# A change to a kernel

A Trainium2 kernel in raw Bass. Each change is traced through the code before it is run; then its result is given, and at the end why.

## The inputs

From the reference program:

~~~python
kernel_name = 'mk_metaformer_d2_conv_nchw512_r2_2c0a2f'
~~~

The reference program's inputs, by name, type and shape:

~~~text
x: float32 [4, 256, 32, 32]
L0_conv_norm_g: float32 [256]
L0_conv_norm_b: float32 [256]
L0_conv_in_proj_w: float32 [256, 64]
L0_conv_conv_w: float32 [128, 4]
L0_conv_conv_b: float32 [128]
L0_conv_x_proj_w: float32 [36, 128]
L0_conv_dt_proj_w: float32 [128, 4]
L0_conv_dt_proj_b: float32 [128]
L0_conv_A_log: float32 [128, 16]
L0_conv_D_param: float32 [128]
L0_conv_out_proj_w: float32 [64, 128]
L0_conv_proj_w: float32 [256, 256]
L0_conv_proj_b: float32 [256]
L0_conv_skip_scale: float32 [1]
L0_ffn_kernel: float32 [256, 256]
L0_ffn_bias: float32 [256]
L0_ffn_input_scale: float32 [1]
L0_ffn_kernel_scale: float32 [1]
L0_ffn_output_grad_scale: float32 [1]
L1_conv_gn_gamma: float32 [256]
L1_conv_gn_beta: float32 [256]
L1_conv_wq: float32 [256, 256]
L1_conv_bq: float32 [256]
L1_conv_wk: float32 [256, 256]
L1_conv_bk: float32 [256]
L1_conv_wv: float32 [256, 256]
L1_conv_bv: float32 [256]
L1_conv_wp: float32 [256, 256]
L1_conv_bp: float32 [256]
L1_ffn_gate_w: float32 [8, 256]
L1_ffn_w1: float32 [8, 1024, 256]
L1_ffn_b1: float32 [8, 1024]
L1_ffn_w2: float32 [8, 256, 1024]
L1_ffn_b2: float32 [8, 256]
~~~

## The kernel

This version passes the check below. Parts that the changes do not touch are left out, as marked.

~~~python
import math
from collections import namedtuple
from contextlib import ExitStack
import concourse.bass as bass
from concourse import mybir
F32 = mybir.dt.float32
BF16 = mybir.dt.bfloat16
U32 = mybir.dt.uint32
ALU = mybir.AluOpType
ACT = mybir.ActivationFunctionType
AX_X = mybir.AxisListType.X
P = 128
B, C, L = 4, 256, 1024
CT = C // P
NH = 2
HL = L // NH
NC = 4
DM = C // NC
DI = 128
NS = 16
# ... lines 21 to 27 left out
NB = L // P
E = 8
HID = 1024
# ... lines 31 to 39 left out
SERIES_TOP = ((LOG_CUBIC[0] * LOG_SERIES + LOG_CUBIC[1]) * LOG_SERIES + LOG_CUBIC[2]) * LOG_SERIES
LOG_SCALE = 1.0 / (1.0 + LOG_SERIES)
# ... lines 42 to 47 stand in the diff
TOK = B * L
# ... lines 49 to 55 stand in the diff
    return i % NS in TURNED_DRIVES[i // NS]
def turned_drives(i):
# ... lines 58 to 88 left out
ROUTING_CONSTANTS = (("iota_e", [P, NG_, E]), ("iota_p", [P, P]), ("iota_u", [P, UNITS]), ("token", [P, 2, NG_, 2]),
                     ("empty", [P, NT]), ("before", [P, P]))
# ... lines 91 to 97 stand in the diff
        def sem(name):
            return ctx.enter_context(nc.semaphore(name))
# ... lines 100 to 112 left out
        psum = ctx.enter_context(nc.psum_tensor("psum", [P, 8, 512], F32))
        ident = sb("ident", [P, P])
# ... lines 115 to 117 left out
        proj_w = sb("proj_w", [P, CT, C])
# ... lines 119 to 160 left out
        dt_w = shared(DI)
# ... lines 162 to 176 left out
        XC = shared(NC, L)
# ... lines 178 to 186 left out
        X = shared(NB, C)
# ... lines 188 to 230 left out
        decays = [psum[:, 2 * k:2 * k + 2, :].rearrange("p h n -> p (h n)") for k in range(2)]
        op = psum[:, 2:4, :]
# ... lines 233 to 239 stand in the diff
        fold_dve = sem("fold_dve"); fold_pe = sem("fold_pe")
# ... lines 241 to 243 left out
        xi_ready = sem("xi_ready"); xc_done = sem("xc_done"); z_ready = sem("z_ready"); sz_done = sem("sz_done")
        dtp_ready = sem("dtp_ready"); bcp_ready = sem("bcp_ready")
        sp_abs = sem("sp_abs"); sp_exp = sem("sp_exp"); sp_ln = sem("sp_ln"); sp_log = sem("sp_log"); sp_relu = sem("sp_relu"); sp_sq = sem("sp_sq"); sp_step = sem("sp_step")
# ... lines 247 to 258 left out
        val_done = sem("val_done"); q_step = sem("q_step"); qt_ready = sem("qt_ready"); qc_done = sem("qc_done")
# ... lines 260 to 265 left out
        qk_rows_ready = sem("qk_rows_ready"); qk_rows_done = sem("qk_rows_done")
# ... lines 267 to 273 stand in the diff
        first_loads = [
            (ident[:, :], t["c_ident"]), (cols[:, :], t["cols"]), (in_w[0:DM, :], t["in_wT"]), (in_w[DM:P, :], t["in_wT"]),
# ... lines 276 to 288 left out
        def _(sp):
# ... lines 290 to 293 left out
            def store_x3(b):
                sp.wait_ge(x3_done, (b + 1) * 4)
                sp.dma_start(out[0:TOK, :].rearrange("(b n p) c -> b p n c", n=NB, p=P)[b], X2[:, :, :]).then_inc(stored, 16)
            def store_tm(b):
                sp.wait_ge(tm_done, (b + 1) * NB)
                sp.dma_start(xm_rows.rearrange("(b n p) c -> b p n c", n=NB, p=P)[b], TM).then_inc(stored, 16)
            def store_bc(b):
                sp.wait_ge(brow_ready, b + 1)
                sp.dma_start(bc_rows[bass.ds(b, 1)].rearrange("o n l -> (o n) l"), BCF).then_inc(brow_stored, 16)
# ... lines 303 to 308 left out
            def load_b(b, i):
# ... lines 310 to 318 left out
                sp.dma_start(B_REP[k], row.broadcast_to((P, L))).then_inc(b_loaded[k], 16)
            def load_c(b, i):
# ... lines 321 to 326 left out
                sp.dma_start(c_rep(q), row.broadcast_to((P, L))).then_inc(c_loaded_rows[q % 2], 16)
# ... lines 328 to 332 left out
            for name, _ in ROUTING_CONSTANTS:
                sp.dma_start(routing[name][:], t["c_" + name]).then_inc(c_loaded, 16)
# ... lines 335 to 349 left out
            with sp.Fori(1, B) as b:
# ... lines 351 to 358 left out
                for i in range(4, NI + 2):
# ... lines 360 to 363 left out
                    if i == NEXT_AT:
                        sp.wait_ge(stored, b * 32)
# ... lines 366 to 376 left out
            sp.wait_ge(ym_done, B * NC)
# ... lines 378 to 381 left out
            sp.wait_ge(x1_done, B * NB)
            sp.dma_start(W2[:, E - 1, :, :], t["w2T"][E - 1]).then_inc(experts_loaded, 16)
# ... lines 384 to 390 stand in the diff
        def _(pe):
            def mm(o, lhsT, rhs, start, stop, **k):
                return nc.tensor.matmul(o, lhsT, rhs, start=start, stop=stop, **k)
            def turn(o, src):
                return nc.tensor.transpose(o, src, ident[:, :])
            def xhat_turn(b, c):
                pe.wait_ge(xhat_done, b * NB + NB)
                for n in range(NB):
# ... lines 399 to 405 stand in the diff
                for k in range(TAPS):
                    o = PAD - TAPS + 1 + k + h * HL
                    for u in range(2):
                        q = slice(DM * u, DM * u + DM)
                        i = mm(psum[:, 4 + 2 * u + h, :], conv_in_w[q, k, :], XN[q, j, o:o + HL], k == 0,
                               k == TAPS - 1)
                        if k == TAPS - 1:
                            i.then_inc(xi_ready, 1)
            def dt_linear(b, c):
                pe.wait_ge(xc_done, (b * NC + c // 2 * 2) * NH + (4 if c else 3))
# ... lines 416 to 423 stand in the diff
                               skip_group_check=True)
                i.then_inc(bcp_ready, 1)
            def bc_minus(b, q):
                pe.wait_ge(bc_part, b * 3 + q + 1)
                pe.wait_ge(brow_ready, b + 1)
                for h in range(NH):
                    i = mm(psum[:, 6 + h, :], minus_b[:, :], BC_PARTS[q][:, h * HL:(h + 1) * HL], False, q == 1,
                           skip_group_check=True)
                i.then_inc(bc_rest, 1)
            def bc_turn(b):
                pe.wait_ge(sp_relu, (b + 1) * NC)
                pe.wait_ge(brow_ready, b + 1)
                for n in range(NB):
                    i = turn(psum[:, 4 + n // 4, (n % 4) * P:(n % 4 + 1) * P], BCF[:, n * P:(n + 1) * P])
                i.then_inc(tok_turned, 1)
            def z_pair(b, j):
# ... lines 440 to 442 left out
                for h in range(NH):
                    if j:
                        pe.wait_ge(sz_done, b * NC * NH + 2 * h + 2)
# ... lines 446 to 493 left out
            def ffn(p, h):
                pe.wait_ge(qc_done, p * 2 + h + 1)
                for k in (2 * h, 2 * h + 1):
                    for n in (2 * k, 2 * k + 1):
                        at = psum[:, k, (n % 2) * C:(n % 2 + 1) * C]
# ... lines 499 to 521 left out
            def group_var(p):
                pe.wait_ge(g_step, p * 5 + 2)
                pe.wait_ge(gram_done, p * 3 + 3)
                mm(psum[:, 0, 0:2], group_w[:, :], g_sq, True, True).then_inc(g_var_ready, 1)
# ... lines 526 to 546 left out
            def attend(p):
# ... lines 548 to 559 left out
                mm(psum[:, 0, 0:C], ones_row, bp_row, False, True).then_inc(fb_ready, 1)
            def out_linear(p, ks):
                pe.wait_ge(f_done, p * 4 + 4)
                for k in ks:
                    bank = PO_BANKS[k]
# ... lines 565 to 570 left out
                    i.then_inc(po_ready, 1)
            def tm_turn(p, h):
                pe.wait_ge(x3_done, p * 4 + (2 + 2 * h))
# ... lines 574 to 577 left out
            def gate(p):
                for h in range(NH):
                    pe.wait_ge(xmt_done, p * 2 + h + 1)
# ... lines 581 to 585 left out
            def start(b):
# ... lines 587 to 615 stand in the diff
                ffn(p, 0)
                q_turn(p, 1)
                if go_on:
# ... lines 619 to 643 left out
                if go_on:
                    z_pair(b, 0)
                tm_turn(p, 0)
# ... lines 647 to 652 stand in the diff
                def read_done(i):
# ... lines 654 to 732 left out
            mm(psum[:, 3, 0:DI], xproj_dt[:, :], dtw[:, :], True, True).then_inc(prep_pe, 1)
# ... lines 734 to 740 left out
        def _(act):
# ... lines 742 to 769 left out
            def silu_x(b, j):
                for h in range(NH):
                    for u in range(2):
# ... lines 773 to 781 stand in the diff
            def bc_part_of(b, q):
                if q:
                    act.wait_ge(bc_rest, b * 2 + q)
                nc.scalar.activation(halves(BC_PARTS[q]), psum[:, 6:8, :], ACT.Copy).then_inc(bc_part, 1)
            def read_bc(b):
                act.wait_ge(bcp_ready, b + 1)
                nc.scalar.activation(halves(BCF), psum[:, 6:8, :], ACT.Copy).then_inc(brow_ready, 1)
                bc_part_of(b, 0)
            def bc_tokens(b):
                act.wait_ge(tok_turned, b * (NC + 1) + 1)
                at = psum[:, 4:6, :].rearrange("p g (n c k) -> p (g n) c k", n=4, c=NC)[:, :, :, 0:NS]
                nc.scalar.activation(B_TOK, at, ACT.Copy).then_inc(tok_copied, 1)
            def exp_of(b, c):
                n = b * NC + c
                e = DT[:, c, :]
                act.wait_ge(sp_abs, n + 1)
                nc.scalar.activation(e, e, ACT.Exp, scale=-1.0).then_inc(sp_exp, 1)
                act.wait_ge(sp_exp, n + 1)
                nc.scalar.activation(log_tile(c), e, ACT.Ln, scale=LOG_SCALE, bias=log_shift[:, :]).then_inc(sp_log, 1)
            def logs_of(b, c):
                n = b * NC + c
                if c >= 2:
                    act.wait_ge(sp_step, b * (NC * SP_STEPS) + ((c - 1) * SP_STEPS))
                nc.scalar.activation(square_tile(c), DT[:, c, :], ACT.Square, scale=SERIES_SCALE,
                                     bias=series_shift[:, :]).then_inc(sp_sq, 1)
                act.wait_ge(sp_log, n + 1)
                nc.scalar.activation(log_tile(c), log_tile(c), ACT.Relu).then_inc(sp_ln, 1)
            def silu_z(b, j):
# ... lines 810 to 813 left out
                for h in range(NH):
                    for u in range(2):
                        act.wait_ge(z_ready, (b * NC + 2 * j) * NH + 2 * h + u + 1)
# ... lines 817 to 830 left out
            def token_norm(k, p, h, dst, src, signal):
                act.wait_ge(rs_done[k], p * NRS[k] + (h + 1) * (NRS[k] // 2))
                for n in range(4 * h, 4 * h + 4):
                    nc.scalar.activation(dst[:, n, 0:C], src[:, n, :], ACT.Identity, scale=token_rs[:, k, n:n + 1],
                                         bias=token_nb[:, k, n:n + 1]).then_inc(signal, 1)
# ... lines 836 to 840 left out
            def q_copy(p, h):
                act.wait_ge(qt_ready, p * 2 + h + 1)
                nc.scalar.activation(QBC[:, :, h * HL:(h + 1) * HL], psum[:, 2 * h:2 * h + 2, :], ACT.Copy).then_inc(qc_done, 1)
# ... lines 844 to 873 left out
            def tm_copy(p, h):
                act.wait_ge(tm_turned, p * 2 + h + 1)
                nc.scalar.activation(XMT[:, :, h * HL:(h + 1) * HL], psum[:, TM_BANKS[h]:TM_BANKS[h] + 2, :],
                                     ACT.Copy).then_inc(xmt_done, 1)
            def start(b):
# ... lines 879 to 882 left out
                    first_square(b, n)
# ... lines 884 to 914 stand in the diff
                    affine(b, 0)
                    affine(b, 1)
                for h in range(NH):
                    token_sqrt(0, p, h, eps5[:, :])
                for h in range(NH):
                    token_sqrt(1, p, h, scal[:, 7:8])
                    token_norm(1, p, h, VAL, X1, val_done)
                if go_on:
                    silu_x(b, 0)
# ... lines 924 to 933 stand in the diff
                nc.scalar.preload_act_table_set(EXP_LN)
                if go_on:
                    exp_of(b, 0)
# ... lines 937 to 943 left out
                hc_copy(p, 1)
# ... lines 945 to 954 stand in the diff
                    for c in range(2, NC):
                        exp_of(b, c)
# ... lines 957 to 970 left out
            def scans(b, after):
                def decay(i):
                    c, s = i // NS, i % NS
                    if i == 0 and after:
                        act.wait_ge(xmt_done, b * 2)
# ... lines 976 to 991 left out
                def scale_blocks(i):
# ... lines 993 to 996 left out
                    done = sum(n for at, n in behind.items() if at < i)
# ... lines 998 to 1007 left out
                for i in range(NI):
# ... lines 1009 to 1023 left out
                        first_square(b + 1, n)
                    if k == 2 and n == 0:
# ... lines 1026 to 1031 stand in the diff
            scans(0, False)
            with act.Fori(1, B) as b:
# ... lines 1034 to 1037 left out
        def _(pool):
# ... lines 1039 to 1044 left out
            def steps_of_dt(b, c):
                pool.wait_ge(sp_relu, b * NC + c + 1)
                pool.wait_ge(sp_step, b * (NC * SP_STEPS) + (c * SP_STEPS + SP_STEPS))
                nc.gpsimd.tensor_tensor(DT[:, c, :], DTX[:, c, :], log_tile(c), ALU.add).then_inc(dt_done, 1)
                pool.wait_ge(xc_done, b * (NC * NH) + (c * NH + (NH if c % 2 else NH + 1)))
                pool.wait_ge(dt_done, b * NC + (c + 1))
                nc.gpsimd.tensor_tensor(DTX[:, c, :], DT[:, c, :], XC[:, c, :], ALU.mult).then_inc(dtx_done, 1)
# ... lines 1052 to 1113 left out
        def _(dve):
# ... lines 1115 to 1135 left out
            def log1p(b, c):
                n = b * NC + c
                t, log = square_tile(c), log_tile(c)
                dve.wait_ge(sp_sq, n + 1)
                v.scalar_tensor_tensor(t, t, SERIES_REST, DT[:, c, :], ALU.add, ALU.mult).then_inc(sp_step, 1)
                dve.wait_ge(sp_step, n * SP_STEPS + 1)
                dve.wait_ge(sp_ln, n + 1)
                v.scalar_tensor_tensor(log, t, SERIES_TOP, log, ALU.min, ALU.add).then_inc(sp_step, 1)
                dve.wait_ge(sp_step, n * SP_STEPS + 2)
# ... lines 1145 to 1152 left out
            def rstd(k, p, h):
                m = slice(4 * h, 4 * h + 4)
                done = p * NRS[k] + h * (NRS[k] // 2)
# ... lines 1156 to 1192 left out
            def quantize(p, h):
                m = slice(4 * h, 4 * h + 4)
                val, mag = VAL[:, m, :], MAG[:, m, :]
                done = [p * 10 + 5 * h, 0]
                def step(i):
                    done[1] += 1
                    i.then_inc(q_step, 1)
                    dve.wait_ge(q_step, done[0] + done[1])
# ... lines 1201 to 1277 left out
            def out_weight(p):
                for c in range(CT):
                    dve.wait_ge(f_ready, p * 2 + c + 1)
                    at, off = slice(c * P, c * P + P), slice((1 - c) * P, (1 - c) * P + P)
# ... lines 1282 to 1320 left out
            def route(p):
# ... lines 1322 to 1324 left out
            def between(p, b):
                go_on = b is not None
# ... lines 1327 to 1347 left out
            def scans(b):
# ... lines 1349 to 1374 left out
                def last_chunk():
                    c, p0 = NC - 1, DM * ((NC - 1) % 2)
                    for h in range(NH):
                        at = slice(h * HL, (h + 1) * HL)
# ... lines 1379 to 1385 left out
                    for h in range(NH):
                        at = slice(h * HL, (h + 1) * HL)
# ... lines 1388 to 1453 left out
            for c in range(CT):
                fold(v.tensor_copy(NBR[:, c, :], NBB[:, c:c + 1].broadcast_to((P, P))))
            assert folds[0] == FOLD_NBR
# ... lines 1457 to 1462 stand in the diff
            assert folds[0] == FOLD_WG
# ... lines 1464 to 1468 left out
            fold(v.tensor_tensor(proj_w[:, :, :], proj_w[:, :, :], psum[:, 2, 0:C].unsqueeze(1).broadcast_to((P, CT, C)),
                                 ALU.subtract))
# ... lines 1471 to 1477 stand in the diff
                between(b - 1, b)
                scans(b)
            between(B - 1, None)
PREP_EPS, PREP_DVE, PREP_ALL = 6, 11, 11 + 3 + 2 + 6 + 5 + 1
# ... lines 1482 to 1486 left out
PO_BANKS = (2, 3, 1, 0)
TM_BANKS = (2, 0)
NRS = (2, 4, 4)
def lay_out(inp):
# ... lines 1491 to 1542 left out
    a["c_iota_u"] = np.ascontiguousarray(np.broadcast_to(first, (P, UNITS)))
    blocks = P * np.arange(NG_, dtype=np.float32)[None, :] + TOK * np.arange(1, 3, dtype=np.float32)[:, None]
    a["c_token"] = np.ascontiguousarray(np.stack([np.broadcast_to(blocks, (P, 2, NG_)),
# ... lines 1546 to 1552 stand in the diff
        def sem(name):
            return ctx.enter_context(nc.semaphore(name))
        psum = ctx.enter_context(nc.psum_tensor("psum_moe", [P, 8, 512], F32))
        iota_e, iota_p, iota_u, token, empty, before = (routing[name] for name, _ in ROUTING_CONSTANTS)
        ident = sb("m_ident", [P, P])
        b1 = sb("b1", [P, E, HB])
        b2 = sb("b2", [P, E, C])
        ones = sb("ones", [P, P])
# ... lines 1561 to 1573 stand in the diff
        STARTS = sb("starts", [P, 2, E])
        TEC = sb("tec", [P, UNITS, 2 * E])
        TEF = sb("tef", [P, UNITS])
        TEI = sb("tei", [P, UNITS], U32)
        TE = sb("te", [P, UNITS], mybir.dt.int32)
        ROWF = sb("rowf", [P, NT])
        EMPTY = sb("empty_row", [P, NT])
        ROW, TAB, GIX, SCAT = (sb(n, [P, NT], U32) for n in ("row", "tab", "gix", "scat"))
# ... lines 1582 to 1593 stand in the diff
        route = sem("route"); route_exp = sem("route_exp"); rank_ready = sem("rank_ready")
        onehot_ready = sem("onehot_ready"); onehot_used = sem("onehot_used"); onehot_tile = sem("onehot_tile")
        tab_step = sem("tab_step"); tab_done = sem("tab_done")
        gates_turned = sem("gates_turned"); gates_copied = sem("gates_copied"); gates_stored = sem("gates_stored")
# ... lines 1598 to 1602 left out
        C_ALL = 16 * len(consts)
        def width(u):
            return 2 if not isinstance(u, int) or u < PAIRS else 1
        def first_tile(u):
            return 2 * u if not isinstance(u, int) or u < PAIRS else u + PAIRS
# ... lines 1608 to 1612 left out
        def _(sp):
            for d, s in consts:
                sp.dma_start(d, s).then_inc(c_loaded, 16)
            sp.wait_ge(gates_copied, 1)
            sp.dma_start(gate_rows.rearrange("(a p) o -> a (p o)", p=P), P21T[:, :]).then_inc(gates_stored, 16)
            sp.wait_ge(gates_stored, 16)
            sp.wait_ge(added, NT * 16)
        @block.gpsimd
        def _(pool):
            def gather(tile):
                k = slots(tile)
                if tile >= 4:
                    pool.wait_ge(t1_ready, (tile // 2 if tile < 2 * PAIRS else tile - PAIRS) - 1)
                pool.indirect_dma_start(XG[:, k, :], None, xm_rows,
                                        bass.IndirectOffsetOnAxis(ap=TAB[:, tile:tile + 1], axis=0)).then_inc(xg_ready[k], 16)
            def gather_gate(tile):
                pool.indirect_dma_start(PS[:, tile:tile + 1], None, gate_rows,
                                        bass.IndirectOffsetOnAxis(ap=GIX[:, tile:tile + 1], axis=0)).then_inc(
                                            gate_there[slots(tile)], 16)
            def scatter_add(tile):
                pool.wait_ge(y_done, tile + 1)
                if tile:
# ... lines 1635 to 1676 stand in the diff
                if not isinstance(u, int) or u >= 2:
                    pe.wait_ge(xgt_done, u - 1)
                for j in range(width(u)):
# ... lines 1680 to 1683 left out
            def up(u, k):
                w = width(u) * P
                pe.wait_ge(w1_copied, u + 1)
                pe.wait_ge(xgt_done, u + 1)
                for h in range(NH):
                    if not isinstance(u, int) or u:
                        pe.wait_ge(gelu_done, u * 2 + (h - 1))
                    for q in range(4):
                        for c in range(CT):
                            m = mm(psum[:, 2 * h + q // 2, (q % 2) * 2 * P:(q % 2) * 2 * P + w],
                                   W1S[:, k, c, (4 * h + q) * P:(4 * h + q + 1) * P], XGT[:, k, c, 0:w],
                                   c == 0, c == CT - 1)
                    m.then_inc(m1_ready, 1)
            def down(u, k):
                e = pe.value_load(TE[0:1, bass.ds(u, 1)], min_val=0, max_val=E - 1)
                if not isinstance(u, int) or u:
                    pe.wait_ge(y_biased, first_tile(u))
                pe.wait_ge(gelu_done, u * 2 + 2)
                for j in range(width(u)):
                    for q in range(HB):
# ... lines 1704 to 1714 stand in the diff
                down(u - 1, (k + 1) % 2)
# ... lines 1716 to 1725 left out
            down(UNITS - 1, (UNITS - 1) % 2)
        @block.scalar
# ... lines 1728 to 1733 stand in the diff
                w = width(u) * P
                e = act.value_load(TE[0:1, bass.ds(u, 1)], min_val=0, max_val=E - 1)
                if not isinstance(u, int) or u >= 2:
                    act.wait_ge(m2_ready, first_tile(u - 1) if isinstance(u, int) else u * 2 - 2)
# ... lines 1738 to 1752 left out
        def _(dve):
            v = nc.vector
            done = [0]
            def step(i):
                done[0] += 1
                i.then_inc(route, 1)
                dve.wait_ge(route, done[0])
# ... lines 1760 to 1773 left out
            step(v.scalar_tensor_tensor(LG2[:, :, :], OH1[:, :, :], -3.0e38, logits[:, :, :], ALU.mult, ALU.add))
            best(LG2[:, :, :], M2[:, :], OH2[:, :, :])
            step(v.tensor_tensor(DIF[:, :], M2[:, :], M1[:, :], ALU.subtract))
# ... lines 1777 to 1782 stand in the diff
            def flat(x):
# ... lines 1784 to 1808 left out
            for j, oh in enumerate((OH1, OH2)):
                step(v.tensor_tensor(EQ[:, :, :], oh[:, :, :], POS[:, :, :], ALU.mult))
                step(v.tensor_reduce(SLF[:, :], EQ[:, :, :], AX_X, ALU.add))
                step(v.tensor_copy(SLOT[:, j, :], SLF[:, :]))
            step(v.tensor_scalar(LO_I[:, :, :], SLOT[:, :, :], P - 1, None, ALU.bitwise_and))
# ... lines 1814 to 1847 stand in the diff
                table[0] += 1
# ... lines 1849 to 1852 left out
            v.tensor_scalar(TAB[:, :], ROW[:, :], TOK - 1, None, ALU.bitwise_and).then_inc(tab_done, 1)
            dve.wait_ge(tab_done, 1)
            v.tensor_scalar(GIX[:, :], ROW[:, :], 2 * TOK - 1, None, ALU.bitwise_and)
            table_step(v.tensor_copy(ROWF[:, :], ROW[:, :]))
# ... lines 1857 to 1862 stand in the diff
                v.tensor_copy(XGT[:, k, :, 0:w], psum[:, 6 + k, :].rearrange("p (c m) -> p c m", c=CT)[:, :, 0:w]).then_inc(xgt_done, 1)
            def copy_weights(u, k):
                e = dve.value_load(TE[0:1, bass.ds(u, 1)], min_val=0, max_val=E - 1)
                if not isinstance(u, int) or u >= 2:
                    dve.wait_ge(m1_ready, u * 2 - 2)
                v.tensor_copy(W1S[:, k, :, :].unsqueeze(1), W1[:, bass.ds(e, 1), :, :]).then_inc(w1_copied, 1)
            def result(u, j, there, free):
# ... lines 1870 to 1877 left out
                dve.wait_ge(gate_there[there[1]], there[2])
# ... lines 1879 to 1885 stand in the diff
            rows_turned(2, 0)
# ... lines 1887 to 1906 left out
def kernel(**inputs):
# ... lines 1908 to 1914 left out
    xm_rows = nc.dram_tensor("xm_rows", (B * L, C), F32).ap()
    gate_rows = nc.dram_tensor("gate_rows", (2 * TOK, 1), F32).ap()
    bc_rows = nc.dram_tensor("bc_rows", (B, P, L), F32).ap()
    with ExitStack() as ctx:
# ... lines 1919 to 1926 stand in the diff
~~~

## The check

Each version is built for the chip and then run in the instruction-level simulator with its race detector on. The run must end, and the outputs must be finite and agree with the reference within bounds. A version can fail by a data race, a semaphore race, a deadlock, NaN or inf, wrong values, a read of memory that it has not written, or a refusal by the build. The simulator fills memory that was never written with NaN and refuses most reads of bytes that still belong to an earlier tile. The race detector takes semaphore waits and drains, with what follows from them, as order. Queue order serves between TensorE's matmuls and transposes, except in the row-tile case below; on another engine it does not order a compute instruction's write after an earlier compute instruction's read, whatever the distance. It also counts as data races, when nothing orders them, two engines on one PSUM bank and 32-partition quadrant, reads included; two matmuls from different row tiles of one tiling mode into one bank and quadrant; and two Pool instructions in which different Q7 cores both read or both write the same 16 partitions, the cores being counted from each operand's start partition. A wait on an engine's compute instruction covers its earlier compute instructions. Most reads of SBUF or PSUM bytes last written under another tensor's name are refused, padding included.

## Change 1, to the kernel above

~~~diff
--- before.py
+++ after.py
@@ -42,6 +42,8 @@
 SP_STEPS = 2
 EXP_LN = "natural_log_exp_and_others"
 SQRT = "sqrt_and_others"
+SILU = "silu_and_others"
+GELU = "gelu_and_others"
 ROUND_AT = 1.5 * 2.0 ** 20
 NG_ = B * NB
 NT = 2 * B * L // P + E - 1
@@ -49,7 +51,7 @@
 PAIRS = 32
 UNITS = PAIRS + NT - 2 * PAIRS
 OUT_ROWS = TOK + 2 * P
-R_DIF, R_CHOSEN, R_ALL = 14, 15, 56
+R_DIF, R_CHOSEN, R_PLACES, R_ALL = 14, 15, 51, 58
 def on_pool(i):
     return i % NS in POOL_READS[i // NS]
 def is_turned(i):
@@ -91,7 +93,7 @@
 def expert_weights(experts):
     return (experts[:, 0:E * CT * HID].rearrange("p (e c h) -> p e c h", e=E, c=CT),
             experts[:, E * CT * HID:EXPERT_FLOATS].rearrange("p (e k c) -> p e k c", e=E, k=HB))
-def build_front(nc, t, out, xm_rows, bc_rows, logits, routing, experts):
+def build_front(nc, t, out, xm_rows, bc_rows, logits, routing, experts, stored):
     with ExitStack() as ctx:
         def sb(name, shape, dt=F32):
             return ctx.enter_context(nc.sbuf_tensor(f"{name}_sb", shape, dt))
@@ -233,7 +235,7 @@
         crep = psum[:, 4:6, :]
         ysum = psum[:, 6:8, :]
         TURNED = (4, 6)
-        DT_BANK = (4, 6, 6, 4)
+        DT_BANK, FIRST_DT_BANK = (4, 6, 6, 4), (4, 6, 4, 4)
         S_BANKS = (2, 3)
         w_first = sem("w_first"); w_rest = sem("w_rest"); c_loaded = sem("c_loaded"); experts_loaded = sem("experts_loaded")
         prep_dve = sem("prep_dve"); prep_act = sem("prep_act"); prep_pe = sem("prep_pe")
@@ -267,7 +269,7 @@
         sc_ready = sem("sc_ready"); sm_step = sem("sm_step"); sm_exp = sem("sm_exp"); sm_rec = sem("sm_rec")
         att_done = sem("att_done"); pa_ready = sem("pa_ready"); pa_done = sem("pa_done")
         f_ready = sem("f_ready"); f_done = sem("f_done"); fb_ready = sem("fb_ready"); fb_sum = sem("fb_sum"); fb_done = sem("fb_done")
-        po_ready = sem("po_ready"); x3_done = sem("x3_done"); stored = sem("stored")
+        po_ready = sem("po_ready"); x3_done = sem("x3_done")
         tm_done = sem("tm_done"); log_done = sem("log_done"); tm_turned = sem("tm_turned"); xmt_done = sem("xmt_done")
         gate_ready = sem("gate_ready"); gate_done = sem("gate_done")
         block = ctx.enter_context(nc.Block())
@@ -384,7 +386,6 @@
             store_x3(B - 1)
             store_tm(B - 1)
             sp.wait_ge(experts_loaded, 2 * E * 16)
-            sp.wait_ge(stored, B * 32)
             sp.wait_ge(next_loaded, (B + 1) * 16)
             sp.wait_ge(c_loaded, 16 * len(ROUTING_CONSTANTS))
         @block.tensor
@@ -399,7 +400,9 @@
                     i = turn(psum[:, TURNED[c] + n // 4, (n % 4) * P:(n % 4 + 1) * P], X2[:, n, c * P:(c + 1) * P])
                 i.then_inc(xh_turned, 1)
             def conv_pair(b, j, h):
-                if j:
+                if j and isinstance(b, int):
+                    pe.wait_ge(xc_done, b * NC * NH + 2 * h + 2)
+                elif j:
                     pe.wait_ge(sp_relu, b * NC + 2)
                 else:
                     pe.wait_ge(x_aff, b * CT + CT)
@@ -416,8 +419,17 @@
                 for h in range(NH):
                     i = mm(psum[:, DT_BANK[c] + h, :], dt_w[:, :], XC[:, c, h * HL:(h + 1) * HL], True, True)
                 i.then_inc(dtp_ready, 1)
+            def first_dt_linear(b, c):
+                if c < 2:
+                    pe.wait_ge(xc_done, (b * NC + 2) * NH + (3 + c))
+                else:
+                    pe.wait_ge(sp_relu, b * NC + (1 if c == 2 else 3))
+                bank = FIRST_DT_BANK[c]
+                for h in range(NH):
+                    i = mm(psum[:, bank + h, :], dt_w[:, :], XC[:, c, h * HL:(h + 1) * HL], True, True)
+                i.then_inc(dtp_ready, 1)
             def bc_linear(b):
-                pe.wait_ge(sp_relu, b * NC + 3)
+                pe.wait_ge(sp_relu, b * NC + (2 if isinstance(b, int) else 3))
                 for h in range(NH):
                     for c in range(NC):
                         i = mm(psum[32 * c:32 * c + 32, 6 + h, :], bc_w[:, :], XC[:, c, h * HL:(h + 1) * HL], True, False,
@@ -587,29 +599,35 @@
                 xhat_turn(b, 0)
                 xhat_turn(b, 1)
                 pe.wait_ge(prep_dve, PREP_DVE)
-                conv_pair(b, 0, 0)
-                conv_pair(b, 0, 1)
-                dt_linear(b, 0)
-                dt_linear(b, 1)
+                for j in range(2):
+                    conv_pair(b, j, 0)
+                    conv_pair(b, j, 1)
+                first_dt_linear(b, 0)
+                first_dt_linear(b, 1)
+                first_dt_linear(b, 2)
+                bc_linear(b)
+                first_dt_linear(b, 3)
+                bc_minus(b, 0)
+                bc_turn(b)
                 fold_weights()
-                conv_pair(b, 1, 0)
-                conv_pair(b, 1, 1)
+                bc_minus(b, 1)
                 fold_mean()
-                dt_linear(b, 2)
-                dt_linear(b, 3)
-                bc_linear(b)
-                bc_turn(b)
-                bc_minus(b, 0)
-                bc_minus(b, 1)
                 z_pair(b, 0)
                 z_pair(b, 1)
                 pe.wait_ge(fold_dve, FOLD_DVE)
+            def keep_warm(signal, counts, columns):
+                for k in counts:
+                    pe.wait_ge(signal, k)
+                    mm(psum[:, 7, 0:columns], ident[:, :], proj_w[:, 0, 0:columns], True, True)
             def between(p, b):
                 go_on = b is not None
                 proj(p)
                 if go_on:
                     conv_pair(b, 0, 0)
                     conv_pair(b, 0, 1)
+                if not go_on:
+                    keep_warm(val_done, [p * NB + n + 1 for n in range(4)], P)
+                    keep_warm(q_step, [p * 10 + n + 1 for n in range(4)], C)
                 q_turn(p, 0)
                 if go_on:
                     dt_linear(b, 0)
@@ -647,6 +665,8 @@
                 tm_turn(p, 1)
                 if go_on:
                     z_pair(b, 1)
+                else:
+                    keep_warm(xmt_done, [p * 2 + 1] * 4, P)
                 gate(p)
             def scans(b):
                 pe.wait_ge(sz_done, (b + 1) * NC * NH)
@@ -773,9 +793,9 @@
                         act.wait_ge(xi_ready, (b * NC + 2 * j) * NH + 2 * h + u + 1)
                         nc.scalar.activation(XC[:, 2 * j + u, h * HL:(h + 1) * HL], psum[:, 4 + 2 * u + h, :], ACT.Silu,
                                              bias=dcols[:, 0:1]).then_inc(xc_done, 1)
-            def read_dt(b, c):
+            def read_dt(b, c, banks):
                 n = b * NC + c
-                at = psum[:, DT_BANK[c]:DT_BANK[c] + 2, :]
+                at = psum[:, banks[c]:banks[c] + 2, :]
                 act.wait_ge(dtp_ready, n + 1)
                 nc.scalar.activation(halves(DT[:, c, :]), at, ACT.Abs, bias=dcols[:, 1:2]).then_inc(sp_abs, 1)
                 nc.scalar.activation(halves(DTX[:, c, :]), at, ACT.Relu, bias=dcols[:, 1:2]).then_inc(sp_relu, 1)
@@ -884,31 +904,31 @@
                 first_std(b)
                 for n in range(NB):
                     first_norm(b, n)
+                nc.scalar.preload_act_table_set(SILU)
                 act.wait_ge(w_first, W_FIRST)
                 affine(b, 0)
                 affine(b, 1)
+                silu_x(b, 0)
+                silu_x(b, 1)
+                for c in range(NC - 1):
+                    read_dt(b, c, FIRST_DT_BANK)
+                read_bc(b)
+                read_dt(b, NC - 1, FIRST_DT_BANK)
+                nc.scalar.preload_act_table_set(EXP_LN)
                 act.wait_ge(w_rest, W_REST)
                 nc.scalar.activation(a_neg[:, :], alog[:, :], ACT.Exp).then_inc(prep_act, 1)
-                silu_x(b, 0)
-                read_dt(b, 0)
-                read_dt(b, 1)
-                nc.scalar.preload_act_table_set(EXP_LN)
-                for c in range(2):
+                for c in range(NC):
                     exp_of(b, c)
+                    if c == 0:
+                        act.wait_ge(prep_dve, PREP_ALL)
+                        bc_tokens(b)
+                    if c < 2:
+                        bc_part_of(b, c + 1)
                     logs_of(b, c)
-                silu_x(b, 1)
-                read_dt(b, 2)
-                read_dt(b, 3)
-                read_bc(b)
-                nc.scalar.preload_act_table_set(EXP_LN)
-                for c in range(2, NC):
-                    exp_of(b, c)
-                    logs_of(b, c)
-                    if c == 2:
-                        bc_tokens(b)
-                    bc_part_of(b, c - 1)
+                nc.scalar.preload_act_table_set(SILU)
                 silu_z(b, 0)
                 silu_z(b, 1)
+                nc.scalar.preload_act_table_set(EXP_LN)
             def between(p, b):
                 go_on = b is not None
                 if go_on:
@@ -924,10 +944,10 @@
                 q_copy(p, 0)
                 nc.scalar.preload_act_table_set(SQRT)
                 if go_on:
-                    read_dt(b, 0)
+                    read_dt(b, 0, DT_BANK)
                 q_copy(p, 1)
                 if go_on:
-                    read_dt(b, 1)
+                    read_dt(b, 1, DT_BANK)
                 for h in range(NH):
                     token_sqrt(2, p, h, eps6[:, :])
                     token_norm(2, p, h, XT, X2, h_done)
@@ -945,10 +965,10 @@
                 scores(p)
                 if go_on:
                     logs_of(b, 1)
-                    read_dt(b, 2)
+                    read_dt(b, 2, DT_BANK)
                 softmax(p)
                 if go_on:
-                    read_dt(b, 3)
+                    read_dt(b, 3, DT_BANK)
                 attend(p)
                 if go_on:
                     read_bc(b)
@@ -1026,6 +1046,7 @@
                         first_std(b + 1)
                     if k == 3:
                         first_norm(b + 1, n)
+            nc.scalar.preload_act_table_set(SQRT)
             act.wait_ge(prep_dve, PREP_EPS)
             start(0)
             act.wait_ge(prep_dve, PREP_ALL)
@@ -1457,6 +1478,7 @@
             dve.wait_ge(prep_act, 1)
             prep(v.tensor_scalar(a_neg[:, :], a_neg[:, :], -1.0, None, ALU.mult))
             assert steps[0] == PREP_ALL
+            log1p(0, 0)
             dve.wait_ge(fold_pe, 1)
             fold(v.tensor_tensor(CB[:, :], psum[:, 2, 0:C], CB[:, :], ALU.add))
             fold(v.tensor_tensor(proj_w[:, :, :], proj_w[:, :, :], NG.unsqueeze(2).broadcast_to((P, CT, C)), ALU.mult))
@@ -1471,7 +1493,7 @@
             fold(v.tensor_tensor(gate_w[:, :, :], gate_w[:, :, :], psum[:, 2, C:C + E].unsqueeze(1).broadcast_to((P, CT, E)),
                                  ALU.subtract))
             assert folds[0] == FOLD_DVE
-            for c in range(NC):
+            for c in range(1, NC):
                 log1p(0, c)
             scans(0)
             with dve.Fori(1, B) as b:
@@ -1546,7 +1568,7 @@
                                                   np.broadcast_to(r[:, None, None], (P, 2, NG_))], axis=3))
     a["c_before"] = (r[:, None] < r[None, :]).astype(np.float32)
     return a
-def build_moe(nc, t, xm_rows, gate_rows, logits, routing, experts, out):
+def build_moe(nc, t, xm_rows, gate_rows, logits, routing, experts, out, stored):
     with ExitStack() as ctx:
         def sb(name, shape, dt=F32):
             return ctx.enter_context(nc.sbuf_tensor(f"{name}_sb", shape, dt))
@@ -1561,13 +1583,16 @@
         restart = sb("restart", [P, E, NG_])
         W1, W2 = expert_weights(experts)
         EQ, CAND, OH1, OH2, LG2, POS = (sb(n, [P, NG_, E]) for n in ("eq", "cand", "oh1", "oh2", "lg2", "pos"))
+        W1S = sb("w1s", [P, 2, CT, HID])
+        XG = sb("XG", [P, 4, C])
         TOT, INCL = (sb(n, [P, E, NG_]) for n in ("tot", "incl"))
         M1, M2, IDX, DIF, EX, SLF = (sb(n, [P, NG_]) for n in ("m1", "m2", "idx", "dif", "ex", "slf"))
         P21 = sb("p21", [P, 2, NG_])
         P21T = sb("p21t", [2 * NG_, P])
         SLOT = sb("slot", [P, 2, NG_], U32)
         LO_I, HI_I = (sb(n, [P, 2, NG_], U32) for n in ("lo_i", "hi_i"))
-        LO, HI = (sb(n, [P, 2, NG_]) for n in ("lo", "hi"))
+        LO, HI = (sb(n, [P, 2, NG_], BF16) for n in ("lo", "hi"))
+        TOKB = sb("tokb", [P, 2, 2, NG_], BF16)
         PADI, PAIRI = (sb(n, [P, E], U32) for n in ("padi", "pairi"))
         PADF, PAIRF, ODDF, PINC, OINC, OSTART, SHIFT, DELTA = (
             sb(n, [P, E]) for n in ("padf", "pairf", "oddf", "pinc", "oinc", "ostart", "shift", "delta"))
@@ -1582,12 +1607,11 @@
         PS = sb("ps", [P, NT])
         HGT = sb("hgt", [P, 2, HB, 2 * P])
         onehots = HGT[:, 0, :, :].rearrange("p k m -> p (k m)").bitcast(BF16)
-        OLO = onehots[:, 0:16 * P].rearrange("p (g k m) -> p g k m", g=2, k=8)
-        TILE1 = onehots[:, 16 * P:16 * (P + NT)].rearrange("p (g k t) -> p g k t", g=2, k=8)
-        OHI = HGT[:, 1, :, :].rearrange("p k m -> p (k m)").bitcast(BF16)[:, 0:32 * NT].rearrange(
-            "p (g k i t) -> p g k i t", g=2, k=8, i=2)
-        W1S = sb("w1s", [P, 2, CT, HID])
-        XG = sb("XG", [P, 4, C])
+        OLO = onehots[:, 0:16 * P].rearrange("p (g m k) -> p g m k", g=2, k=8)
+        TILE1 = onehots[:, 16 * P:16 * (P + NT)].rearrange("p (g t k) -> p g t k", g=2, k=8)
+        upper = HGT[:, 1, :, :].rearrange("p k m -> p (k m)").bitcast(BF16)
+        OHI = upper[:, 0:32 * NT].rearrange("p (g n k) -> p g n k", g=2, k=8)
+        IOTA8 = upper[:, 32 * NT:32 * NT + 8 * P].rearrange("p (m k) -> p m k", k=8)
         XGT = sb("XGT", [P, 2, CT, 2 * P])
         YS = sb("YS", [P, 4, C])
         c_loaded = sem("c_loaded")
@@ -1635,42 +1659,50 @@
                     pool.wait_ge(added, tile * 16)
                 pool.indirect_dma_start(out, bass.IndirectOffsetOnAxis(ap=SCAT[:, tile:tile + 1], axis=0),
                                         YS[:, tile % 4, :], None, compute_op=ALU.add).then_inc(added, 16)
+            pool.wait_ge(stored, B * 32)
             pool.wait_ge(tab_done, 1)
-            for tile in range(4):
+            for tile in range(6):
                 gather(tile)
             pool.wait_ge(tab_done, 2)
             pool.wait_ge(gates_stored, 16)
-            for tile in range(8):
+            for tile in range(4):
                 gather_gate(tile)
-                if tile >= 4:
-                    gather(tile)
+            gather(6)
+            gather(7)
             for u in range(UNITS):
                 for j in range(2):
                     if j < width(u):
                         scatter_add(first_tile(u) + j)
                     if u + 4 < UNITS and j < width(u + 4):
                         gather(first_tile(u + 4) + j)
-                        gather_gate(first_tile(u + 4) + j)
+                    if u + 2 < UNITS and j < width(u + 2):
+                        gather_gate(first_tile(u + 2) + j)
         @block.tensor
         def _(pe):
             def mm(o, lhsT, rhs, start, stop, **k):
                 return nc.tensor.matmul(o, lhsT, rhs, start=start, stop=stop, **k)
+            def keep_warm(signal, counts, columns):
+                for k in counts:
+                    pe.wait_ge(signal, k)
+                    mm(psum[:, 7, 0:columns], before[:, :], before[:, 0:columns], True, True)
+            keep_warm(route, range(2, R_CHOSEN), P)
             pe.wait_ge(route, R_CHOSEN)
             flat = LG2[:, :, :].rearrange("p n e -> p (n e)")
             mm(psum[:, 0, 0:NG_ * E], before[:, :], flat, True, True)
             mm(psum[:, 1, 0:NG_ * E], ones[:, :], flat, True, True).then_inc(rank_ready, 1)
+            keep_warm(route, range(R_CHOSEN + 2, R_PLACES, 2), P)
             for g in range(8):
                 pe.wait_ge(onehot_ready, 2 * g + 2)
                 for k in range(8):
-                    i = mm(psum[:, 2, 0:2 * NT], OLO[:, g % 2, k, :],
-                           OHI[:, g % 2, k, :, :].rearrange("p i t -> p (i t)"), g == 0 and k == 0,
+                    i = mm(psum[:, 2, 0:2 * NT], OLO[:, g % 2, :, k], OHI[:, g % 2, :, k], g == 0 and k == 0,
                            g == 7 and k == 7)
                 i.then_inc(onehot_used, 1)
-                if g == 0:
-                    pe.wait_ge(route, R_ALL)
-                    pe.wait_ge(c_loaded, C_ALL)
-                    nc.tensor.transpose(psum[0:2 * NG_, 3, 0:P], P21[:, :, :].rearrange("p j n -> p (j n)"),
-                                        ident[:, :]).then_inc(gates_turned, 1)
+            keep_warm(tab_done, (1, 2), P)
+            keep_warm(route, range(R_PLACES + 1, R_ALL), P)
+            pe.wait_ge(route, R_ALL)
+            pe.wait_ge(c_loaded, C_ALL)
+            nc.tensor.transpose(psum[0:2 * NG_, 3, 0:P], P21[:, :, :].rearrange("p j n -> p (j n)"),
+                                ident[:, :]).then_inc(gates_turned, 1)
             def turn_rows(u, k, ready):
                 for j in range(width(u)):
                     pe.wait_ge(xg_ready[2 * k + j], ready)
@@ -1704,11 +1736,9 @@
                         m = mm(psum[:, 4 + j, 0:C], HGT[:, k, q, j * P:(j + 1) * P], W2[:, bass.ds(e, 1), q, :],
                                q == 0, q == HB - 1)
                     m.then_inc(m2_ready, 1)
-            pe.wait_ge(route, R_ALL)
-            pe.wait_ge(c_loaded, C_ALL)
             turn_rows(0, 0, 16)
+            up(0, 0)
             turn_rows(1, 1, 16)
-            up(0, 0)
             def step(u, k, ready):
                 turn_rows(u + 1, (k + 1) % 2, ready)
                 up(u, k)
@@ -1728,6 +1758,7 @@
         def _(act):
             act.wait_ge(route, R_DIF)
             nc.scalar.activation(EX[:, :], DIF[:, :], ACT.Exp).then_inc(route_exp, 1)
+            nc.scalar.preload_act_table_set(GELU)
             act.wait_ge(route, R_ALL)
             act.wait_ge(c_loaded, C_ALL)
             def gelu(u, k):
@@ -1777,6 +1808,8 @@
             assert done[0] == R_DIF
             step(v.tensor_tensor(LG2[:, :, :], OH1[:, :, :], OH2[:, :, :], ALU.add))
             assert done[0] == R_CHOSEN
+            step(v.tensor_copy(IOTA8[:, :, :], iota_p[:, :].unsqueeze(2).broadcast_to((P, P, 8))))
+            step(v.tensor_copy(TOKB[:, :, :, :].rearrange("p i j n -> p j n i"), token[:, :, :, :]))
             dve.wait_ge(rank_ready, 1)
             step(v.tensor_copy(TOT[:, :, :].rearrange("p e n -> p n e"),
                                psum[:, 1, 0:NG_ * E].rearrange("p (n e) -> p n e", n=NG_)))
@@ -1814,34 +1847,22 @@
             step(v.tensor_scalar(HI_I[:, :, :], SLOT[:, :, :], 7, None, ALU.logical_shift_right))
             step(v.tensor_copy(LO[:, :, :], LO_I[:, :, :]))
             step(v.tensor_copy(HI[:, :, :], HI_I[:, :, :]))
-            dve.wait_ge(route_exp, 1)
-            step(v.tensor_scalar(P21[:, 0, :], EX[:, :], 1.0, None, ALU.add))
-            step(v.reciprocal(P21[:, 1, :], P21[:, 0, :]))
-            step(v.tensor_tensor(P21[:, 0, :], EX[:, :], P21[:, 1, :], ALU.mult))
-            early = done[0]
-            assert early == R_ALL - 4
+            assert done[0] == R_PLACES
             lo, hi = (x[:, :, :].rearrange("p j n -> p (j n)") for x in (LO, HI))
-            tok = token[:, :, :, :].rearrange("p j n i -> p (j n) i")
+            tok = TOKB[:, :, :, :].rearrange("p i j n -> p i (j n)")
             for g in range(8):
                 s = slice(8 * g, 8 * g + 8)
                 if g >= 2:
                     dve.wait_ge(onehot_used, g - 1)
-                v.tensor_tensor(OLO[:, g % 2, :, :], iota_p[:, :].unsqueeze(1).broadcast_to((P, 8, P)),
-                                lo[:, s].unsqueeze(2).broadcast_to((P, 8, P)), ALU.is_equal).then_inc(onehot_ready, 1)
-                v.tensor_tensor(TILE1[:, g % 2, :, :], iota_p[:, 0:NT].unsqueeze(1).broadcast_to((P, 8, NT)),
-                                hi[:, s].unsqueeze(2).broadcast_to((P, 8, NT)), ALU.is_equal).then_inc(onehot_tile, 1)
+                v.tensor_tensor(TILE1[:, g % 2, :, :], IOTA8[:, 0:NT, :], hi[:, s].unsqueeze(1).broadcast_to((P, NT, 8)),
+                                ALU.is_equal).then_inc(onehot_tile, 1)
+                v.tensor_tensor(OLO[:, g % 2, :, :], IOTA8[:, :, :], lo[:, s].unsqueeze(1).broadcast_to((P, P, 8)),
+                                ALU.is_equal).then_inc(onehot_ready, 1)
                 dve.wait_ge(onehot_tile, g + 1)
-                v.tensor_tensor(OHI[:, g % 2, :, :, :], TILE1[:, g % 2, :, :].unsqueeze(2).broadcast_to((P, 8, 2, NT)),
-                                tok[:, s, :].unsqueeze(3).broadcast_to((P, 8, 2, NT)), ALU.mult).then_inc(onehot_ready, 1)
-                if g == 0:
-                    step(v.tensor_tensor(TEC[:, :, :], STARTS[:, :, :].rearrange("p a e -> p (a e)").unsqueeze(1).broadcast_to(
-                        (P, UNITS, 2 * E)), iota_u[:, :].unsqueeze(2).broadcast_to((P, UNITS, 2 * E)), ALU.is_le))
-                    step(v.tensor_reduce(TEF[:, :], TEC[:, :, :], AX_X, ALU.add))
-                    step(v.tensor_scalar(TEI[:, :], TEF[:, :], -1.0, None, ALU.add))
-                    step(v.tensor_scalar(TE[:, :].bitcast(U32), TEI[:, :], E - 1, None, ALU.bitwise_and))
-                    assert done[0] == R_ALL
-            dve.wait_ge(gates_turned, 1)
-            v.tensor_copy(P21T[:, :], psum[0:2 * NG_, 3, 0:P]).then_inc(gates_copied, 1)
+                for i in range(2):
+                    m = v.tensor_tensor(OHI[:, g % 2, i * NT:(i + 1) * NT, :], TILE1[:, g % 2, :, :],
+                                        tok[:, i, s].unsqueeze(1).broadcast_to((P, NT, 8)), ALU.mult)
+                m.then_inc(onehot_ready, 1)
             dve.wait_ge(onehot_used, 8)
             table = [0]
             def table_step(i):
@@ -1857,6 +1878,16 @@
             table_step(v.scalar_tensor_tensor(EMPTY[:, :], ROWF[:, :], 1.0, empty[:, :], ALU.is_lt, ALU.mult))
             table_step(v.tensor_copy(ROWF[:, :], TAB[:, :]))
             v.tensor_tensor(SCAT[:, :], ROWF[:, :], EMPTY[:, :], ALU.add).then_inc(tab_done, 1)
+            step(v.tensor_tensor(TEC[:, :, :], STARTS[:, :, :].rearrange("p a e -> p (a e)").unsqueeze(1).broadcast_to(
+                (P, UNITS, 2 * E)), iota_u[:, :].unsqueeze(2).broadcast_to((P, UNITS, 2 * E)), ALU.is_le))
+            step(v.tensor_reduce(TEF[:, :], TEC[:, :, :], AX_X, ALU.add))
+            step(v.tensor_scalar(TEI[:, :], TEF[:, :], -1.0, None, ALU.add))
+            step(v.tensor_scalar(TE[:, :].bitcast(U32), TEI[:, :], E - 1, None, ALU.bitwise_and))
+            dve.wait_ge(route_exp, 1)
+            step(v.tensor_scalar(P21[:, 0, :], EX[:, :], 1.0, None, ALU.add))
+            step(v.reciprocal(P21[:, 1, :], P21[:, 0, :]))
+            step(v.tensor_tensor(P21[:, 0, :], EX[:, :], P21[:, 1, :], ALU.mult))
+            assert done[0] == R_ALL
             def rows_turned(u, k):
                 w = width(u) * P
                 dve.wait_ge(t1_ready, u + 1)
@@ -1879,7 +1910,10 @@
                 dve.wait_ge(y_biased, tile + 1)
                 v.tensor_scalar(ys, ys, PS[:, bass.ds(tile, 1)], None, ALU.mult).then_inc(y_done, 1)
             dve.wait_ge(c_loaded, C_ALL)
+            dve.wait_ge(stored, B * 32)
             copy_weights(0, 0)
+            dve.wait_ge(gates_turned, 1)
+            v.tensor_copy(P21T[:, :], psum[0:2 * NG_, 3, 0:P]).then_inc(gates_copied, 1)
             rows_turned(0, 0)
             copy_weights(1, 1)
             rows_turned(1, 1)
@@ -1919,8 +1953,9 @@
         logits = ctx.enter_context(nc.sbuf_tensor("logits_sb", [P, NG_, E], F32))
         routing = {name: ctx.enter_context(nc.sbuf_tensor(name + "_sb", shape, F32)) for name, shape in ROUTING_CONSTANTS}
         experts = ctx.enter_context(nc.sbuf_tensor("experts_sb", [P, EXPERT_FLOATS], F32))
-        build_front(nc, t, out, xm_rows, bc_rows, logits, routing, experts)
-        build_moe(nc, t, xm_rows, gate_rows, logits, routing, experts, out)
+        stored = ctx.enter_context(nc.semaphore("stored"))
+        build_front(nc, t, out, xm_rows, bc_rows, logits, routing, experts, stored)
+        build_moe(nc, t, xm_rows, gate_rows, logits, routing, experts, out, stored)
     r = run_bass_kernel_spmd(nc, [arrays], core_ids=[0])
     got = r.results[0]["out"]
     return np.ascontiguousarray(got[0:TOK].reshape(B, L, C).transpose(0, 2, 1)).reshape(B, C, 32, 32)
~~~

### Trace

1. Diff in order.
- Constants: SILU, GELU; R_PLACES 51, R_ALL 58.
- `stored` becomes an argument allocated outside both builders; SP's final `sp.wait_ge(stored, B * 32)` goes.
- FIRST_DT_BANK (4,6,4,4), new waits in `conv_pair` and `bc_linear`, new `first_dt_linear`: PSUM banks 4 to 7.
- PE `start` is reordered; `keep_warm` writes bank 7 in `between`.
- ACT `read_dt` takes banks; `start` is reordered; tables are preloaded.
- DVE moves `log1p(0, 0)` ahead of `fold_pe`.
- MoE: W1S and XG are allocated earlier; LO, HI, TOKB in BF16; OLO, TILE1, OHI relaid; IOTA8 in HGT; the gather order, the warm matmuls and the TEC/P21 steps move; `stored` waits on Pool and DVE.

2. `conv_pair(0, 1, h)`. It writes banks 4+h and 6+h once `xc_done` reaches 2h+2. `silu_x(0,0)` runs h0u0, h0u1, h1u0, h1u1, reading banks 4, 6, 5, 7. For h=0, value 2 frees 4 and 6. For h=1, value 4 frees 5 and 7. It closes.

3. `first_dt_linear`.
- c=0 waits `xc_done` 7. The seventh Silu is j=1 h1u0, the last reader of bank 5, and XC[:,0] is complete.
- c=1 waits 8, which frees 6 and 7.
- c=2 waits `sp_relu` 1, so the Abs and Relu of c=0 have left banks 4,5.
- `bc_linear` waits `sp_relu` 2, so 6,7 are free, and XC is complete from value 8.
- c=3 waits 3, so 4,5 are free.
- ACT runs read_dt 0, 1, 2, `read_bc`, read_dt 3, which is the PE order. No cycle.

4. BC chain. `bc_minus(0,0)` waits `bc_part` 1 and `brow_ready` 1, so ACT has left 6,7; it accumulates with start False after `bc_linear`. `bc_turn` waits `sp_relu` 4 and then overwrites 4,5. ACT then does a_neg, exp_of(0), a wait for PREP_ALL, `bc_tokens` (tok_turned 1), and `bc_part_of(0,1)` (bc_rest 1). DVE reaches PREP_ALL after `prep_act` 1, which a_neg has already given.

5. Can `log1p(0,0)` on DVE deadlock? It needs `sp_sq` 1 and `sp_ln` 1 from `logs_of(0,0)`. That needs `tok_turned` and `bc_rest` 1, both issued by PE before `fold_weights()`. For c=1, ACT needs `bc_rest` 2, issued after `fold_weights`; DVE has already passed log1p or has its inputs coming. c=2 waits `sp_step` 2 from log1p(0); c=3 waits 4 from log1p(1), which DVE reaches after its folds. `fold_mean` stands before nothing that ACT needs for c=1 to 3. There is no cycle in the printed lines.

6. Are the weights ready earlier than before? Previously `silu_x` followed `act.wait_ge(w_rest, W_REST)`; now it follows W_FIRST only. It reads `dcols`; PE reads `bc_w` and `minus_b` before `fold_weights`. PE waits PREP_DVE, and `cols` is printed in first_loads. The writers of dcols, bc_w and minus_b are left out, so this stays a residual risk that no printed line turns into a failure.

7. Front `keep_warm`, b None. It writes bank 7 after `proj(p)`. With go_on, `conv_pair` uses banks 4 to 7 at that same point, so the last between leaves bank 7 otherwise unused. `val_done` p*8+1..4, `q_step` p*10+1..4 and `xmt_done` p*2+1 are all reached before the PE work that follows is needed. The ysum reads precede VAL through proj. proj_w[:,0,0:256] lies inside [P,2,256].

8. Route counts. The old early value was 56-4=52 with three P21 steps, so 49 before them; adding IOTA8 and TOKB gives 51 = R_PLACES. Four TE steps and three P21 steps give 58 = R_ALL.

9. One-hot memory. NT = 64+7 = 71. HGT holds 2048 floats, or 4096 bf16, per half. OLO and TILE1 take 2048+1136=3184. OHI takes 2272 and IOTA8 1024, 3296 in all. Both fit, and IOTA8 is written under HGT before it is read. The bf16 values: lo, iota and r are below 128; hi is below 128 too; the block terms are 128 times at most 95, so eight bits hold them. The product is exact and PE accumulates in fp32.

10. One-hot order. For g=0, TILE1, then OLO gives 1, two OHI halves give 2; PE waits 2. For g=2, DVE waits `onehot_used` 1, which covers PE's reads of slot 0 and, through `onehot_ready` 2, DVE's own reads of TILE1. For g=7 PE waits 16, and `onehot_used` reaches 8. The i=0 OHI half has no increment, but PE's wait on the next DVE instruction's increment covers it. `OLO[:, g%2, :, k]` is [P,128] with step 8 and the moving operand is 142 columns; dim 0 is still the partition.

11. MoE warm matmuls. `route` 2 to 14, then 17 to 49 step 2, then tab_done 1, 2, then 52 to 57, are all met by DVE without needing later PE work. Bank 7 is read by DVE only after `turn_rows(1,1)`, later in PE order. `before` is a routing constant awaited in the front.

12. P21T. DVE copies bank 3 after `gates_turned`, before `rows_turned(0,0)`. `up(0,0)` writes banks 0 to 3 after `xgt_done` 1, whose instruction follows that copy, so the bank conflict suspected here is excluded.

13. Pool deadlock? Tiles 4 and 5 wait `t1_ready` 1, from `turn_rows(0)` with tiles 0 and 1. Gates then wait for `gates_stored`, which needs gates_turned and DVE only. Tiles 6,7 wait `t1_ready` 2, from `turn_rows(1)` after `up(0,0)`, which needs only weights and XGT 0. Gates for u+2 run to u=36, unit 38, the last of 39. Each follows scatter_add of the same slot's earlier unit, so the two gate DMAs on one semaphore do not overlap.

14. `stored` at the join. Pool waits 128 before any gather of xm_rows or add into `out`, and DVE waits 128 before W1S. The Trainium skill on DMA says only the full count shows the data landed; 128 is the total of eight 16s. Could early MoE writes (constants, EQ, HGT) lie over X2 or TM while they are still being stored? Their addresses are left out; W1S and XG, moved earlier, are written only after the wait. This cannot be decided from the printed offsets.

15. Weighing. The PSUM banks, counts, layouts and orders all close. The riskiest new access is the MoE's use of SBUF and DRAM behind unfinished stores, closed for DRAM by `pool.wait_ge(stored, B * 32)` and for W1S by `dve.wait_ge(stored, B * 32)`. What remains, a race over X2/TM bytes or early weights, rests on unprinted lines. The forecast is a pass, with a data race as the likeliest failure.

Verdict before the run: it passes the check (chance of passing: 66 in 100).

### Result

The version passed the check. It also gave the right result on a Trainium2 chip.

## Why change 1 passed

A near version failed with a semaphore race:

~~~text
SemaphoreRace: DVE (I-10998) waits for semaphore $241 gate_there0 >= 16, which can be met by Pool (I-7659) (incremented it to 16) and also by Pool (I-7671) (incremented it to 32): on hardware the wait may pass after either.
~~~

From that version to this one:

~~~diff
--- before.py
+++ after.py
@@ -1666,8 +1666,8 @@
             pool.wait_ge(tab_done, 2)
             pool.wait_ge(gates_stored, 16)
-            for tile in range(8):
+            for tile in range(4):
                 gather_gate(tile)
-                if tile >= 6:
-                    gather(tile)
+            gather(6)
+            gather(7)
             for u in range(UNITS):
                 for j in range(2):
@@ -1676,5 +1676,6 @@
                     if u + 4 < UNITS and j < width(u + 4):
                         gather(first_tile(u + 4) + j)
-                        gather_gate(first_tile(u + 4) + j)
+                    if u + 2 < UNITS and j < width(u + 2):
+                        gather_gate(first_tile(u + 2) + j)
         @block.tensor
         def _(pe):
~~~

The weak place is a wait on `gate_there` while two gate gathers share that semaphore. The printed code places tile 0 and tile 4 in one of four slots (`slots` itself is left out). The near version issued all eight gate gathers (`for tile in range(8)`) before its first `scatter_add`, so the increments to 16 and 32 were both open when DVE waited for 16. The message names that wait and two Pool instructions; that they are the gates of tiles 0 and 4 is likely.

Here four go up front. The gate of unit u+2 comes after `scatter_add(first_tile(u) + j)`, whose `pool.wait_ge(y_done, tile + 1)` follows DVE's multiply, hence its `gate_there` wait.

The old kernel also issued eight. Likely protection: `gather(4)` came after gates 0 to 4, and PE's `turn_rows(2, 0)` waits on that gather before `down(0)`, so both counts preceded DVE's wait. Gathering six tiles first removed that cover.

The rule comes from the message; the Trainium skill's DMA page supports it: completions of two DMAs sharing a semaphore can fill each other's count. The near version on a chip: not run.

The trace in hindsight. The forecast was right. Step 13 decided it: "Each follows scatter_add of the same slot's earlier unit", which is the order the near version lacked. It rested on the left-out `slots`, and did not see that moving gathers 4 and 5 forward took away the old cover. Step 15 gave the riskiest place to the stores instead.

Step 13 also says `gates_stored` "needs gates_turned and DVE only"; SP's wait on `gates_copied` and its store stand between. Step 5's remark that `fold_mean` "stands before nothing that ACT needs for c=1 to 3" holds only for PE's own queue: c=3 waits for log1p(1), which DVE runs after its folds, and these likely wait for `fold_mean` (its body is left out). That adds a dependency, but no cycle in the printed lines. The recounted values (39 units, counts 51 and 58, 3296 of 4096 elements) agree.

The pass settles, for this check, the doubts of steps 6 and 14 about early weights and bytes under unfinished stores. Steps 6, 7 and 14 leaned on left-out lines.

To carry over. When DMA gathers are reordered on a queue, check for every shared semaphore that the next increment is ordered after the consumer's wait on the last one or after the increments which that wait counts, and whether the old order gave cover through a wait on a later gather.
